# A change to a kernel

A Trainium2 kernel in raw Bass for eight cores. Each change is traced through the code before it is run; then its result is given, and at the end why.

## The inputs

From the reference program:

~~~python
kernel_name = 'mk_prb_d1_jaxref_1024_3e473a'
def setup_inputs(seed: int = 0):
    np.random.seed(seed)
    _w = jnp.asarray
    def _L0_attn_setup():
        import jax, jax.numpy as jnp
        import numpy as np
        B, N, D = (8, 2048, 1024)
        key = jax.random.key(seed)
        k1, k2, k3, k4 = jax.random.split(key, 4)
        data = jax.random.normal(k1, (B, N, D), dtype=jnp.float32)
        W1 = jax.random.normal(k2, (1, D), dtype=jnp.float32) * 0.02
        b1 = jnp.zeros((D,), dtype=jnp.float32)
        W2 = jax.random.normal(k3, (2 * D, D), dtype=jnp.float32) * 0.02
        return {'data': data, 'W1': W1, 'b1': b1, 'W2': W2}
    _L0_attn_in = _L0_attn_setup()
    def _L0_ffn_setup():
        import jax, jax.numpy as jnp
        import numpy as np
        D_MODEL, D_FF, RANK = (1024, 4096, 256)
        B, S = (4, 4096)
        key = jax.random.key(seed)
        ks = jax.random.split(key, 7)
        return {'x': jax.random.normal(ks[0], (B, S, D_MODEL), dtype=jnp.float32), 'U1': jax.random.normal(ks[1], (D_MODEL, RANK), dtype=jnp.float32) * 0.02, 'V1': jax.random.normal(ks[2], (RANK, D_FF), dtype=jnp.float32) * 0.02, 'b1': jnp.zeros((D_FF,), dtype=jnp.float32), 'U2': jax.random.normal(ks[3], (D_FF, RANK), dtype=jnp.float32) * 0.02, 'V2': jax.random.normal(ks[4], (RANK, D_MODEL), dtype=jnp.float32) * 0.02, 'b2': jnp.zeros((D_MODEL,), dtype=jnp.float32)}
    _L0_ffn_in = _L0_ffn_setup()
    _d = {
        "L0_attn_data": _L0_attn_in["data"],
        "L0_attn_W1": _L0_attn_in["W1"],
        "L0_attn_b1": _L0_attn_in["b1"],
        "L0_attn_W2": _L0_attn_in["W2"],
        "L0_ffn_U1": _L0_ffn_in["U1"],
        "L0_ffn_V1": _L0_ffn_in["V1"],
        "L0_ffn_b1": _L0_ffn_in["b1"],
        "L0_ffn_U2": _L0_ffn_in["U2"],
        "L0_ffn_V2": _L0_ffn_in["V2"],
        "L0_ffn_b2": _L0_ffn_in["b2"],
    }
    _x0 = _d["L0_attn_data"]
    _d["L0_attn_data"] = jax.random.normal(jax.random.fold_in(jax.random.key(seed), 1), (16, 2048, 1024), dtype=_x0.dtype)
    del _x0
    return _d
~~~

## The kernel

This version passes the check below. Parts that the changes do not touch are left out, as marked.

~~~python
import numpy as np
import ml_dtypes
import concourse.bass as bass
import concourse.mybir as mybir
from contextlib import ExitStack
from concourse.bass_utils import run_bass_kernel_spmd
from concourse.alu_op_type import AluOpType
F32 = mybir.dt.float32
BF16 = mybir.dt.bfloat16
I32 = mybir.dt.int32
AFT = mybir.ActivationFunctionType
AX = mybir.AxisListType
MUL, ADD, SUB, MAX, MIN = (AluOpType.mult, AluOpType.add, AluOpType.subtract,
                           AluOpType.max, AluOpType.min)
NB = 2
SEQ = 2048
D = 1024
DC = 8
NT = 4
LAG = 3
ZCAP = 30.0
SCALES = ((0, 1), (1, 2), (2, 3), (3, 4), (4, 5), (5, 6), (6, 8), (8, 10), (10, 12), (12, 14), (14, 16))
FACTORS = ((0, 4), (4, 6), (6, 8), (8, 12), (12, 16))
VAR_MIN = 1e-5 * 1e-12 / D / (1.0 - 1e-12 / D)
def ring_table():
    order = []
    for b in range(NB):
        order += [("sim", b, i, k) for i in range(16) for k in range(i // 4 + 1)]
        order += [("P", b, t, rc) for t in range(NT) for rc in range(2)]
        for t in range(NT):
            order += [("H", b, t, fc) for fc in range(32)]
            order += [("out", b, i, h) for i in range(4 * t, 4 * t + 4) for h in range(2)]
    at, freed, before = {}, [0] * 4, [None] * 4
    for n, key in enumerate(order):
        bank = n % 4
        at[key] = (bank, n // 4 + 1, before[bank])
        if key[0] == "out":
            _, b, i, h = key
            before[bank] = ("out", 2 * (16 * b + i) + h + 1)
        else:
            freed[bank] += 1
            before[bank] = ("s_free", freed[bank])
    return at
def below_width(i, k):
    return 512 if k < i // 4 else (i % 4) * 128
def chunk_numbers():
    at, n, m, upto = {}, 0, 0, []
    for b in range(NB):
        for i in range(16):
            for k in range(i // 4 + 1):
                has = below_width(i, k) > 0
                at[b, i, k] = (n, m if has else None, upto[n - 4] if n >= 4 else 0)
                n, m = n + 1, m + has
                upto.append(m)
    return at
def build_program():
    nc = bass.Bass("TRN2", target_bir_lowering=False)
    es = ExitStack()
    x = nc.dram_tensor("x", [NB, SEQ, D], F32, kind="ExternalInput")
    W1 = nc.dram_tensor("W1", [128, 8], F32, kind="ExternalInput")
    b1 = nc.dram_tensor("b1", [128, 8], F32, kind="ExternalInput")
    W2 = nc.dram_tensor("W2", [2 * D, D], F32, kind="ExternalInput")
    U1 = nc.dram_tensor("U1", [D, 256], F32, kind="ExternalInput")
    V1 = nc.dram_tensor("V1", [256, 4096], F32, kind="ExternalInput")
    fb1 = nc.dram_tensor("fb1", [128, 32], F32, kind="ExternalInput")
    U2 = nc.dram_tensor("U2", [4096, 256], F32, kind="ExternalInput")
    V2 = nc.dram_tensor("V2", [256, D], F32, kind="ExternalInput")
    b2 = nc.dram_tensor("b2", [1, D], F32, kind="ExternalInput")
    idb = nc.dram_tensor("idb", [128, 128], BF16, kind="ExternalInput")
    out = nc.dram_tensor("out", [NB, SEQ, D], F32, kind="ExternalOutput")
    def sb(name, shape, dt=F32):
        return es.enter_context(nc.sbuf_tensor(name, shape, dt))
    def ps(name, shape, dt=F32):
        return es.enter_context(nc.psum_tensor(name, shape, dt))
    def sem(name):
        return es.enter_context(nc.semaphore("sem_" + name))
# ... lines 77 to 84 left out
    xntok = [sb(f"xntok{i}", [128, 1024], BF16) for i in range(2)]
    hb = sb("hb", [128, 4 * 512], BF16)
    pT = [sb(f"pT{i}", [128, 2 * 512], BF16) for i in range(4)]
    b2b = sb("b2b", [128, 1024])
    bc = sb("bc", [128, 2048])
    identbf = sb("identbf", [128, 128], BF16)
    onesf = sb("onesf", [128, 128])
    w1c = sb("w1c", [128, 8])
    b1c = sb("b1c", [128, 8])
    fb1c = sb("fb1c", [128, 32])
    bnout = sb("bnout", [128, 4 * 12])
    mv = [sb(f"mv{i}", [128, 16 * 2]) for i in range(2)]
    a2 = sb("a2", [128, 32])
# ... lines 98 to 103 left out
    scaled = [sb(f"scaled{i}", [128, 512]) for i in range(4)]
    cpart = sb("cpart", [128, 64])
    csum = sb("csum", [128, 16])
    tiny = sb("tiny", [128, 2])
    rcol = rs[:, :].rearrange("p (i s) -> p i s", s=2)
    acc = cf[:, :].bitcast(F32)
    hbf = [hb[:, i * 512:(i + 1) * 512] for i in range(4)]
    qT = hb[:, 0:1024]
    slots = [stage[:, i * 1024:(i + 1) * 1024] for i in range(12)]
    z32 = [slots[6 + q] for q in range(4)]
    zb = [stage[:, (10 * 2 + q) * 512:(10 * 2 + q + 1) * 512].bitcast(BF16) for q in range(4)]
    sbank = [ps(f"s{i}", [128, 512]) for i in range(4)]
    qbank = [ps(f"q{i}", [128, 512]) for i in range(2)]
    tbank = [ps(f"tb{i}", [128, 512]) for i in range(2)]
    tbf = [t[:, :].bitcast(BF16) for t in tbank]
# ... lines 119 to 124 left out
    u2_in = sem("u2_in")
# ... lines 126 to 137 left out
    rb_copied = sem("rb_copied")
    xn_full = [sem(f"xn_full{i}") for i in range(2)]
    tb_full = [sem(f"tb_full{i}") for i in range(2)]
    tb_free = [sem(f"tb_free{i}") for i in range(2)]
    s_full = [sem(f"s_full{i}") for i in range(4)]
    s_free = [sem(f"s_free{i}") for i in range(4)]
    acc_zero = sem("acc_zero")
    scale_done = sem("scale_done")
    acc_done = sem("acc_done")
    row_done = sem("row_done")
    diag_done = sem("diag_done")
    cb_full = [sem(f"cb_full{i}") for i in range(2)]
    cb_copied = sem("cb_copied")
    z_ready = sem("z_ready")
    exp_done = sem("exp_done")
    ln_done = sem("ln_done")
    cf_done = sem("cf_done")
    q_full = [sem(f"q_full{i}") for i in range(2)]
    qc_done = [sem(f"qc_done{i}") for i in range(2)]
# ... lines 157 to 161 left out
    last_stored = sem("last_stored")
    R = ring_table()
    CH = chunk_numbers()
    def slot_of(b, g):
        return xT[(4 * b + g) % 5]
    def tb_use(b, i):
        return 9 * b + i // 2 + 1
    def freed_before(e, key):
        bank, _, prev = R[key]
        if prev is not None:
            what, value = prev
            e.wait_ge(out_done if what == "out" else s_free[bank], value)
    def bank_full(e, key):
        bank, n, _ = R[key]
        e.wait_ge(s_full[bank], n)
        return bank
# ... lines 178 to 183 left out
    def res_slot(n):
        return 2 + n % 4
    def sync_program(e):
        def tile_in(b, i, slot):
            e.dma_start(out=slots[slot], in_=x[b, i * 128:(i + 1) * 128, :]).then_inc(x_full[slot], 16)
        def residual(n):
            if n < 4:
                e.wait_ge(xn_full[0], 16)
            else:
                e.wait_ge(st_done[n % 4], 16 * (n // 4))
            tile_in(n // 16, n % 16, res_slot(n))
# ... lines 195 to 198 left out
        for dst, src in ((w1c, W1), (b1c, b1), (fb1c, fb1)):
            e.dma_start(out=dst[:, :], in_=src[:, :]).then_inc(const_in, 16)
        e.dma_start(out=b2b[:, :], in_=b2bc).then_inc(b2_in, 16)
        for n in range(4):
# ... lines 203 to 227 left out
    def tensor_program(e):
        def transposes(b, i):
            src, bank = xntok[i % 2], i % 2
            e.wait_ge(xn_full[b], i + 1)
            if tb_use(b, i) > 1:
                e.wait_ge(tb_free[bank], tb_use(b, i) - 1)
            for dc in range(DC):
                ins = e.transpose(tbf[bank][:, dc * 128:(dc + 1) * 128],
                                  src[:, dc * 128:(dc + 1) * 128], identbf[:, :])
            ins.then_inc(tb_full[bank], 1)
        def r_rows(b, m):
            j0, j1 = FACTORS[m] if b == 0 else (4 * m, 4 * m + 4)
            e.wait_ge(r_split[b], m + 1)
            if 5 * b + m > 0:
                e.wait_ge(rb_copied, 5 * b + m)
            if b == 1:
                e.wait_ge(qc_done[1], m + 1)
            for j in range(j0, j1):
                for s in range(2):
                    ins = e.matmul(qbank[1][:, (j - j0) * 128:(j - j0 + 1) * 128],
                                   rs[:, 2 * j + s:2 * j + s + 1].to_broadcast([128, 128]),
                                   identbf[:, :], start=(s == 0), stop=(s == 1))
            ins.then_inc(rb_full, 1)
        def sims(b):
            if b == 0:
                transposes(0, 0)
            for i in range(16):
                g = i // 4
                if b == 0:
                    if i in (3, 5, 7, 9, 13):
                        r_rows(0, (3, 5, 7, 9, 13).index(i))
                    if i < 15:
                        transposes(0, i + 1)
                e.wait_ge(tb_free[i % 2], tb_use(b, i))
                own, s_ = slot_of(b, g), i % 4
                for k in range(g + 1):
                    key = ("sim", b, i, k)
# ... lines 265 to 268 left out
                    for dc in range(DC):
                        ins = e.matmul(sbank[bank][:, 0:w],
                                       own[:, dc * 512 + s_ * 128:dc * 512 + (s_ + 1) * 128],
                                       other[:, dc * 512:dc * 512 + w],
                                       start=(dc == 0), stop=(dc == DC - 1))
                    ins.then_inc(s_full[bank], 1)
        def project(b, t, rc):
            key = ("P", b, t, rc)
            bank = R[key][0]
            freed_before(e, key)
            src = slot_of(b, t)
            for dc in range(DC):
                ins = e.matmul(sbank[bank][:, :], u1sb[:, dc * 256 + rc * 128:dc * 256 + (rc + 1) * 128],
                               src[:, dc * 512:(dc + 1) * 512], start=(dc == 0), stop=(dc == DC - 1))
            ins.then_inc(s_full[bank], 1)
        def spread(b, k):
            if k < 2:
                if b == 1:
                    e.wait_ge(qc_done[0], 4)
                e.wait_ge(rb_copied, 5 if b == 0 else 9)
            else:
                e.wait_ge(tb_free[k - 2], 9 * b + 8)
            e.wait_ge(diag_done, 4 * b + k + 1)
            dst, done = ((qbank[0], cb_full[0]), (qbank[1], cb_full[1]),
                         (tbank[0], tb_full[0]), (tbank[1], tb_full[1]))[k]
            e.matmul(dst[:, :], onesf[:, :], acc[:, k * 512:(k + 1) * 512], start=True, stop=True).then_inc(done, 1)
        def hidden(b, t, fc):
            key = ("H", b, t, fc)
            bank = R[key][0]
            freed_before(e, key)
            for rc in range(2):
                ins = e.matmul(sbank[bank][:, :], v1sb[:, rc * 4096 + fc * 128:rc * 4096 + (fc + 1) * 128],
                               pT[t][:, rc * 512:(rc + 1) * 512], start=(rc == 0), stop=(rc == 1))
            ins.then_inc(s_full[bank], 1)
        def q_add(b, t, fc):
            bank = R["H", b, t, fc][0]
            e.wait_ge(s_free[bank], hidden_freed[b, t, fc])
            for rc in range(2):
                ins = e.matmul(qbank[rc][:, :], u2sb[:, fc * 256 + rc * 128:fc * 256 + (rc + 1) * 128],
                               hbf[fc % 4][:, :], start=(fc == 0), stop=(fc == 31))
                if fc == 31:
                    ins.then_inc(q_full[rc], 1)
        def ffn(b, t):
            for rc in range(2):
                bank = R["P", b, t, rc][0]
                e.wait_ge(s_free[bank], project_freed[b, t, rc])
            if b == 0 and t == 0:
                e.wait_ge(v1_in, 64)
            for fc in range(LAG):
                hidden(b, t, fc)
            for fc in range(32):
                if fc + LAG < 32:
                    hidden(b, t, fc + LAG)
                if fc == 0:
                    if t == 0:
                        e.wait_ge(cb_copied, 2 * b + 2)
                        if b == 0:
                            e.wait_ge(u2_in, 64)
                    else:
                        e.wait_ge(qc_done[0], 4 * b + t)
                        e.wait_ge(qc_done[1], 4 * b + t)
                        if b == 0:
                            e.wait_ge(rb_copied, 5 + t)
                q_add(b, t, fc)
        def out_tokens(b, t, i, h):
            key = ("out", b, i, h)
            bank, s_, src = R[key][0], i % 4, slot_of(b, t)
            freed_before(e, key)
            for dc in range(DC):
                e.matmul(sbank[bank][:, :], src[:, dc * 512 + s_ * 128:dc * 512 + (s_ + 1) * 128],
                         w2sb[:, dc * 1024 + h * 512:dc * 1024 + h * 512 + 512],
                         start=(dc == 0), stop=False)
        def out_ranks(b, t, i, h):
            bank, s_ = R["out", b, i, h][0], i % 4
            for rc in range(2):
                e.matmul(sbank[bank][:, :], qT[:, rc * 512 + s_ * 128:rc * 512 + (s_ + 1) * 128],
                         v2sb[:, rc * 1024 + h * 512:rc * 1024 + h * 512 + 512],
                         start=False, stop=False)
        def out_counters(b, t, i, h, dcs):
            bank, s_ = R["out", b, i, h][0], i % 4
            for dc in dcs:
                ins = e.matmul(sbank[bank][:, :], cf[:, dc * 512 + s_ * 128:dc * 512 + (s_ + 1) * 128],
                               w2sb[:, (8 + dc) * 1024 + h * 512:(8 + dc) * 1024 + h * 512 + 512],
                               start=False, stop=(dc == DC - 1))
            if dcs[-1] == DC - 1:
                ins.then_inc(s_full[bank], 1)
        def out_group(b, t):
            first = [(i, h) for i in (4 * t, 4 * t + 1) for h in range(2)]
            for i, h in first:
                out_tokens(b, t, i, h)
            if b == 0:
                transposes(1, 4 * t)
                transposes(1, 4 * t + 1)
            e.wait_ge(qc_done[0], 4 * b + t + 1)
            e.wait_ge(qc_done[1], 4 * b + t + 1)
            for i, h in first:
                out_ranks(b, t, i, h)
# ... lines 366 to 380 left out
        for b in range(NB):
            sims(b)
            if b == 0:
                e.wait_ge(u1_in, 16)
            for t in range(NT):
                project(b, t, 0)
                project(b, t, 1)
                if t in (1, 2):
                    spread(b, 2 * t - 2)
                    spread(b, 2 * t - 1)
            for t in range(NT):
                ffn(b, t)
                if b == 0 and t == 0:
                    e.wait_ge(w2_in, 128)
                    e.wait_ge(v2_in, 16)
                out_group(b, t)
# ... lines 397 to 405 left out
        bank = R[key][0]
        count[bank] += 1
        {"sim": sims_freed, "P": project_freed, "H": hidden_freed}[key[0]][key[1:]] = count[bank]
    def vector_program(e):
        ncol = 0
        def after(ins):
            nonlocal ncol
            ncol += 1
            ins.then_inc(v_col, 1)
            return ncol
        def settle(ins):
            e.wait_ge(v_col, after(ins))
        def stats(b, i, slot, full):
            e.wait_ge(x_full[slot], full)
            o = bnout[:, 12 * (i % 4):12 * (i % 4) + 12]
            e.bn_stats(o[:, 0:6], slots[slot][:, 0:512])
            settle(e.bn_stats(o[:, 6:12], slots[slot][:, 512:1024]))
            e.bn_aggr(mv[b][:, 2 * i:2 * i + 2], o).then_inc(bn_done[b], 1)
        def columns(v, j0, j1, half):
            return v[:, 16 * half + j0:16 * half + j1]
        def moments(b, j0, j1):
            m2 = mv[b][:, :].rearrange("p (i s) -> p i s", s=2)
            return m2[:, j0:j1, 0], m2[:, j0:j1, 1]
        def scale_square(n):
            j0, j1 = SCALES[n]
            _, var = moments(0, j0, j1)
            e.wait_ge(bn_done[0], j1)
            settle(e.tensor_scalar(out=columns(a2, j0, j1, 0), in0=var, scalar1=1e-5, scalar2=None, op0=ADD))
            e.reciprocal(columns(i2, j0, j1, 0), columns(a2, j0, j1, 0)).then_inc(inv_square, 1)
        def r_squared(m):
            j0, j1 = FACTORS[m]
            _, var = moments(0, j0, j1)
            e.wait_ge(inv_square, next(n for n, (_, k) in enumerate(SCALES) if k == j1) + 1)
            settle(e.scalar_tensor_tensor(out=columns(a2, j0, j1, 1), in0=var, scalar=VAR_MIN,
                                          in1=columns(i2, j0, j1, 0), op0=MAX, op1=MUL))
            e.reciprocal(columns(i2, j0, j1, 1), columns(a2, j0, j1, 1)).then_inc(r_square, 1)
        def column_math(t):
# ... lines 443 to 464 left out
            e.scalar_tensor_tensor(out=biasn[1][:, j0:j1], in0=mean, scalar=-1.0, in1=invs,
                                   op0=MUL, op1=MUL).then_inc(stat_done[1], 1)
            split2(r, rcol[:, j0:j1, 0], rcol[:, j0:j1, 1]).then_inc(r_split[1], 1)
        def split2(src, hi, lo):
            settle(e.tensor_copy(hi, src))
            return e.tensor_tensor(out=lo, in0=src, in1=hi, op=SUB)
        def sim_row(b, i):
            g = i // 4
            for k in range(g + 1):
                bank = bank_full(e, ("sim", b, i, k))
                w = 512 if k < g else (i % 4 + 1) * 128
                if k == g:
                    e.wait_ge(rb_copied, copied_for(b, i))
                n, _, before = CH[b, i, k]
                if before:
                    e.wait_ge(scale_done, before)
                e.scalar_tensor_tensor(out=hbf[n % 4][:, 0:w], in0=sbank[bank][:, 0:w], scalar=0.0,
                                       in1=bc[:, k * 512:k * 512 + w], op0=MAX, op1=MUL,
                                       accum_out=cpart[:, 4 * i + k:4 * i + k + 1]).then_inc(s_free[bank], 1)
        def copied_for(b, i):
            return 9 if b == 1 else next(m for m, (_, j1) in enumerate(FACTORS) if i < j1) + 1
        def row_total(b, g):
            bank = R["sim", b, 4 * g + 3, g][0]
            e.wait_ge(s_free[bank], sims_freed[b, 4 * g + 3, g])
            e.tensor_reduce(out=csum[:, 4 * g:4 * g + 4], in_=cpart[:, 16 * g:16 * g + 16].rearrange(
                "p (i k) -> p i k", k=4), op=ADD, axis=AX.X).then_inc(row_done, 1)
        def row_counters(b):
            e.wait_ge(row_done, 4 * b + 4)
            settle(e.tensor_tensor(out=csum[:, :], in0=csum[:, :], in1=columns(nr[b], 0, 16, 1), op=MUL))
        def diagonal(b, k):
            e.wait_ge(acc_done, CH[b, 15, k][1] + 1)
            for j in range(4 * k, 4 * k + 4):
                part = acc[:, j * 128:(j + 1) * 128]
                ins = e.scalar_tensor_tensor(out=part, in0=identbf[:, :], scalar=csum[:, j:j + 1], in1=part,
                                             op0=MUL, op1=ADD)
            ins.then_inc(diag_done, 1)
        def counters(b, k):
            part = bc[:, k * 512:(k + 1) * 512]
            if k < 2:
                e.wait_ge(cb_full[k], b + 1)
                e.tensor_copy(part, qbank[k][:, :]).then_inc(cb_copied, 1)
            else:
                e.wait_ge(tb_full[k - 2], 9 * b + 9)
                e.tensor_copy(part, tbank[k - 2][:, :]).then_inc(tb_free[k - 2], 1)
        def soft_in(b, t, q):
            if t < 2:
                e.wait_ge(cb_copied, 2 * b + t + 1)
            else:
                e.wait_ge(tb_free[t - 2], 9 * b + 9)
            n = 4 * (4 * b + t) + q
            if n >= 4:
                e.wait_ge(ln_done, n - 3)
            for j in range(2):
                dc = 2 * q + j
                ins = e.tensor_scalar(out=z32[q][:, j * 512:(j + 1) * 512], in0=bc[:, t * 512:(t + 1) * 512],
                                      scalar1=w1c[:, dc:dc + 1], scalar2=b1c[:, dc:dc + 1], op0=MUL, op1=ADD)
            settle(ins)
            settle(e.tensor_copy(zb[q], z32[q]))
            e.tensor_scalar(out=z32[q], in0=z32[q], scalar1=ZCAP, scalar2=None, op0=MIN).then_inc(z_ready, 1)
        def soft_out(b, t, q):
            e.wait_ge(ln_done, 4 * (4 * b + t) + q + 1)
            c = cf[:, q * 1024:(q + 1) * 1024]
            e.tensor_tensor(out=c, in0=c, in1=zb[q], op=MAX).then_inc(cf_done, 1)
        def normalise(i):
            j = i % 4
            slot = j % 2
            e.wait_ge(x_full[slot], loads_before(i, True))
            e.wait_ge(stat_done[1], i // 4 + 1)
            e.wait_ge(tb_full[i % 2], tb_use(1, i - 2) if i >= 2 else tb_use(0, 14 + i))
            e.tensor_scalar(out=xntok[i % 2][:, :], in0=slots[slot], scalar1=nr[1][:, i:i + 1],
                            scalar2=biasn[1][:, i:i + 1], op0=MUL, op1=ADD).then_inc(xn_full[1], 1)
        def loads_before(i, again):
            g, j = i // 4, i % 4
            return 16 * (2 + 4 * g + (2 if again else 0) + j // 2 + 1)
        def out_tile(b, i):
            n = 16 * b + i
            e.wait_ge(res_ready, n + 1)
            for h in range(2):
                bank = bank_full(e, ("out", b, i, h))
                dst = slots[res_slot(n)][:, h * 512:(h + 1) * 512]
                e.tensor_tensor(out=dst, in0=sbank[bank][:, :], in1=dst, op=ADD).then_inc(out_done, 1)
        def tile_stats(i):
            stats(0, i, i % 12, 16 * (i // 12 + 1))
        e.memset(onesf[:, :], 1.0)
        e.memset(cpart[:, :], 0.0).then_inc(set_done, 1)
        e.wait_ge(set_done, 1)
        for b in range(NB):
            if b == 0:
                for i in range(4):
                    tile_stats(i)
                    scale_square(i)
                r_squared(0)
                tile_stats(4)
                scale_square(4)
                tile_stats(5)
                scale_square(5)
                r_squared(1)
                tile_stats(6)
                sim_row(0, 0)
                sim_row(0, 1)
                sim_row(0, 2)
                tile_stats(7)
                scale_square(6)
                r_squared(2)
                sim_row(0, 3)
                sim_row(0, 4)
                tile_stats(8)
                tile_stats(9)
                scale_square(7)
                sim_row(0, 5)
                tile_stats(10)
                sim_row(0, 6)
                tile_stats(11)
                scale_square(8)
                r_squared(3)
                sim_row(0, 7)
                tile_stats(12)
                sim_row(0, 8)
                tile_stats(13)
                scale_square(9)
                sim_row(0, 9)
                tile_stats(14)
                tile_stats(15)
                scale_square(10)
                r_squared(4)
                for i in range(10, 16):
                    sim_row(0, i)
            else:
                e.memset(acc, 0.0).then_inc(acc_zero, 1)
                for i in range(16):
                    sim_row(1, i)
            for g in range(4):
                row_total(b, g)
            row_counters(b)
            for k in range(4):
                diagonal(b, k)
            for k in range(4):
                counters(b, k)
            if b == 0:
                e.wait_ge(const_in, 48)
            for t in range(NT):
                for q in range(4):
# ... lines 607 to 613 left out
                e.wait_ge(q_full[0], 4 * b + t + 1)
                e.tensor_copy(qT[:, 0:512], qbank[0][:, :]).then_inc(qc_done[0], 1)
                for q in range(4):
                    soft_out(b, t, q)
# ... lines 618 to 622 left out
    def scalar_program(e):
        def transposed(b, i):
            bank, s_ = i % 2, i % 4
            e.wait_ge(tb_full[bank], tb_use(b, i))
            dst = slot_of(b, i // 4)[:, :].rearrange("p (c f) -> p c f", c=8)
            e.copy(dst[:, :, s_ * 128:(s_ + 1) * 128],
                   tbf[bank].rearrange("p (c f) -> p c f", c=8)).then_inc(tb_free[bank], 1)
        def inv_root(n):
            j0, j1 = SCALES[n]
            e.wait_ge(inv_square, n + 1)
            e.activation(out=nr[0][:, j0:j1], in_=i2[:, j0:j1], func=AFT.Sqrt).then_inc(inv_done, 1)
        def r_root(m):
            e.wait_ge(r_square, m + 1)
            j0, j1 = FACTORS[m]
            e.activation(out=nr[0][:, 16 + j0:16 + j1], in_=i2[:, 16 + j0:16 + j1], func=AFT.Sqrt,
                         scale=1.0 / D).then_inc(r_done, 1)
        def normalise(i):
            e.wait_ge(stat_done[0], next(n for n, (j0, j1) in enumerate(SCALES) if i < j1) + 1)
            if i >= 2:
                e.wait_ge(tb_full[i % 2], tb_use(0, i - 2))
            e.activation(out=xntok[i % 2][:, :], in_=slots[i % 12], func=AFT.Identity,
                         scale=nr[0][:, i:i + 1], bias=biasn[0][:, i:i + 1]).then_inc(xn_full[0], 1)
        def r_copy(b, m):
            j0, j1 = FACTORS[m] if b == 0 else (4 * m, 4 * m + 4)
            e.wait_ge(rb_full, 5 * b + m + 1)
            e.copy(bc[:, j0 * 128:j1 * 128], qbank[1][:, 0:(j1 - j0) * 128]).then_inc(rb_copied, 1)
        def below(b, i):
            if b == 0:
                e.wait_ge(r_done, next(m for m, (_, j1) in enumerate(FACTORS) if i < j1) + 1)
            for k in range(i // 4 + 1):
                w = below_width(i, k)
                if w:
                    chunk, n, _ = CH[b, i, k]
                    if n >= 4:
                        e.wait_ge(acc_done, n - 3)
                    e.wait_ge(s_free[R["sim", b, i, k][0]], sims_freed[b, i, k])
                    e.activation(out=scaled[n % 4][:, 0:w], in_=hbf[chunk % 4][:, 0:w], func=AFT.Copy,
                                 scale=nr[b][:, 16 + i:17 + i]).then_inc(scale_done, 1)
        def projected(b, t):
            for rc in range(2):
                bank = bank_full(e, ("P", b, t, rc))
                e.copy(pT[t][:, rc * 512:(rc + 1) * 512], sbank[bank][:, :]).then_inc(s_free[bank], 1)
        def soft(b, t, q):
            n = 4 * (4 * b + t) + q
            e.wait_ge(z_ready, n + 1)
            e.activation(out=z32[q], in_=z32[q], func=AFT.Exp).then_inc(exp_done, 1)
            e.wait_ge(exp_done, n + 1)
            e.activation(out=cf[:, q * 1024:(q + 1) * 1024], in_=z32[q], func=AFT.Ln,
                         bias=1.0).then_inc(ln_done, 1)
        def gelu_table():
            e.activation(out=tiny[:, 1:2], in_=tiny[:, 0:1], func=AFT.Gelu_apprx_tanh)
        e.dma_start(out=identbf[:, :], in_=idb[:, :]).then_inc(ident_in, 16)
        e.wait_ge(set_done, 1)
        e.activation(out=tiny[:, 0:1], in_=onesf[:, 0:1], func=AFT.Copy)
        inv_root(0)
        normalise(0)
        inv_root(1)
        normalise(1)
        inv_root(2)
        transposed(0, 0)
# ... lines 683 to 689 left out
        normalise(4)
        transposed(0, 3)
        inv_root(5)
        r_copy(0, 0)
        normalise(5)
        transposed(0, 4)
        r_root(1)
        below(0, 1)
        below(0, 2)
        transposed(0, 5)
        inv_root(6)
        normalise(6)
        r_copy(0, 1)
        below(0, 3)
        below(0, 4)
        r_root(2)
        transposed(0, 6)
        normalise(7)
        below(0, 5)
        r_copy(0, 2)
        transposed(0, 7)
        inv_root(7)
        normalise(8)
        below(0, 6)
        transposed(0, 8)
        normalise(9)
        below(0, 7)
        r_root(3)
        transposed(0, 9)
        inv_root(8)
        normalise(10)
        below(0, 8)
        transposed(0, 10)
        r_copy(0, 3)
        normalise(11)
        below(0, 9)
        transposed(0, 11)
        inv_root(9)
        normalise(12)
        below(0, 10)
        transposed(0, 12)
        normalise(13)
        below(0, 11)
        transposed(0, 13)
        inv_root(10)
        r_root(4)
        normalise(14)
        below(0, 12)
        transposed(0, 14)
        normalise(15)
        r_copy(0, 4)
        below(0, 13)
        transposed(0, 15)
        below(0, 14)
        below(0, 15)
        gelu_table()
        e.wait_ge(const_in, 48)
        for b in range(NB):
            if b == 1:
                e.wait_ge(r_split[1], 4)
                for i in range(16):
                    below(1, i)
            for t in range(NT):
                projected(b, t)
            for t in range(NT):
                for fc in range(32):
                    bank = bank_full(e, ("H", b, t, fc))
                    e.activation(out=hbf[fc % 4][:, :], in_=sbank[bank][:, :], func=AFT.Gelu_apprx_tanh,
                                 bias=fb1c[:, fc:fc + 1]).then_inc(s_free[bank], 1)
                e.wait_ge(q_full[1], 4 * b + t + 1)
                e.copy(qT[:, 512:1024], qbank[1][:, :]).then_inc(qc_done[1], 1)
                for q in range(4):
                    soft(b, t, q)
# ... lines 763 to 768 left out
    def gpsimd_program(e):
        def bias(n):
            j0, j1 = SCALES[n]
            m2 = mv[0][:, :].rearrange("p (i s) -> p i s", s=2)
            minus = biasn[0][:, j0:j1]
            e.wait_ge(bn_done[0], j1)
            e.tensor_scalar(out=minus, in0=m2[:, j0:j1, 0], scalar1=-1.0, scalar2=None,
                            op0=MUL).then_inc(mean_minus, 1)
            e.wait_ge(mean_minus, n + 1)
            e.wait_ge(inv_done, n + 1)
            e.tensor_tensor(out=minus, in0=minus, in1=nr[0][:, j0:j1], op=MUL).then_inc(stat_done[0], 1)
        def r_parts(m):
            j0, j1 = FACTORS[m]
            r = nr[0][:, 16 + j0:16 + j1]
            e.wait_ge(r_done, m + 1)
            e.tensor_copy(rcol[:, j0:j1, 0], r).then_inc(p_split, 1)
            e.wait_ge(p_split, m + 1)
            e.tensor_tensor(out=rcol[:, j0:j1, 1], in0=r, in1=rcol[:, j0:j1, 0], op=SUB).then_inc(r_split[0], 1)
        def add_below(b, i):
            if i == 1:
                e.wait_ge(acc_zero, b + 1)
            for k in range(i // 4 + 1):
                w = below_width(i, k)
                if w:
                    n = CH[b, i, k][1]
                    e.wait_ge(scale_done, n + 1)
                    part = acc[:, k * 512:k * 512 + w]
                    if (b, i, k) in acc_before:
                        e.wait_ge(acc_done, acc_before[b, i, k])
                    e.tensor_tensor(out=part, in0=part, in1=scaled[n % 4][:, 0:w], op=ADD).then_inc(acc_done, 1)
        def load_u1():
            e.dma_start(out=u1sb[:, :].rearrange("p (c r) -> p c r", c=8), in_=u1v).then_inc(u1_in, 16)
        def load_v1(j):
            c, hh = j // 2, j % 2
            e.dma_start(out=v1sb[:, c * 4096 + hh * 2048:c * 4096 + (hh + 1) * 2048],
                        in_=v1v[:, c, hh * 2048:(hh + 1) * 2048]).then_inc(v1_in, 16)
        def load_u2(j):
            e.dma_start(out=u2sb[:, j * 2048:(j + 1) * 2048].rearrange("p (c r) -> p c r", c=8),
                        in_=u2v[:, 8 * j:8 * (j + 1), :]).then_inc(u2_in, 16)
        def load_w2(j):
            e.dma_start(out=w2sb[:, j * 2048:(j + 1) * 2048].rearrange("p (c r) -> p c r", c=2),
                        in_=w2v[:, 2 * j:2 * (j + 1), :]).then_inc(w2_in, 16)
        e.memset(acc, 0.0).then_inc(acc_zero, 1)
        for n in range(4):
            bias(n)
        r_parts(0)
        bias(4)
        bias(5)
        r_parts(1)
        bias(6)
        add_below(0, 1)
        add_below(0, 2)
        add_below(0, 3)
        r_parts(2)
        add_below(0, 4)
        load_u1()
        bias(7)
        add_below(0, 5)
        load_v1(0)
        load_v1(1)
        add_below(0, 6)
        load_v1(2)
        load_v1(3)
        add_below(0, 7)
        r_parts(3)
        bias(8)
        add_below(0, 8)
        load_u2(0)
        load_u2(1)
        add_below(0, 9)
        bias(9)
        load_u2(2)
        load_u2(3)
        add_below(0, 10)
        load_w2(0)
        load_w2(1)
        add_below(0, 11)
        bias(10)
        r_parts(4)
        load_w2(2)
        load_w2(3)
        add_below(0, 12)
        load_w2(4)
        load_w2(5)
        add_below(0, 13)
        load_w2(6)
        load_w2(7)
        add_below(0, 14)
        e.dma_start(out=v2sb[:, :].rearrange("p (c r) -> p c r", c=2), in_=v2v).then_inc(v2_in, 16)
        add_below(0, 15)
        e.wait_ge(b2_in, 16)
        def add_b2(n):
            slot = res_slot(n)
            e.wait_ge(x_full[slot], 16 * ((2 if slot < 4 else 1) + n // 4 + 1))
            e.tensor_tensor(out=slots[slot], in0=slots[slot], in1=b2b[:, :], op=ADD).then_inc(res_ready, 1)
        add_b2(0)
        add_b2(1)
# ... lines 866 to 874 left out
        for k in range(4):
            e.wait_ge(st_done[k], 16 * (7 if k == 3 else 8))
    with nc.Block() as block:
        @block.tensor
        def _(e):
            tensor_program(e)
        @block.vector
        def _(e):
            vector_program(e)
        @block.scalar
        def _(e):
            scalar_program(e)
        @block.gpsimd
        def _(e):
            gpsimd_program(e)
        @block.sync
        def _(e):
            sync_program(e)
# ... lines 893 to 897 left out
    def h(a):
        a = np.asarray(a)
        assert a.dtype == np.float32, a.dtype
        return a
# ... lines 902 to 919 left out
~~~

## The check

Each version is built for the chip and then run in the instruction-level simulator with its race detector on. The run must end, and the outputs must be finite and agree with the reference within bounds. A version can fail by a data race, a semaphore race, a deadlock, NaN or inf, wrong values, a read of memory that it has not written, or a refusal by the build. The simulator fills memory that was never written with NaN and refuses most reads of bytes that still belong to an earlier tile.

## Change 1, to the kernel above

~~~diff
--- before.py
+++ after.py
@@ -19,7 +19,10 @@
 NT = 4
 LAG = 3
 ZCAP = 30.0
-SCALES = ((0, 1), (1, 2), (2, 3), (3, 4), (4, 5), (5, 6), (6, 8), (8, 10), (10, 12), (12, 14), (14, 16))
+SCALES = tuple((i, i + 1) for i in range(8)) + ((8, 10), (10, 12), (12, 14), (14, 16))
+ROW_AT = (3, 5, 7, 9, 12)
+SPREAD_AT = (4, 5, 8, 9)
+SIM_BUFS = 12
 FACTORS = ((0, 4), (4, 6), (6, 8), (8, 12), (12, 16))
 VAR_MIN = 1e-5 * 1e-12 / D / (1.0 - 1e-12 / D)
 def ring_table():
@@ -49,7 +52,7 @@
         for i in range(16):
             for k in range(i // 4 + 1):
                 has = below_width(i, k) > 0
-                at[b, i, k] = (n, m if has else None, upto[n - 4] if n >= 4 else 0)
+                at[b, i, k] = (n, m if has else None, upto[n - SIM_BUFS] if n >= SIM_BUFS else 0)
                 n, m = n + 1, m + has
                 upto.append(m)
     return at
@@ -88,7 +91,7 @@
     b2b = sb("b2b", [128, 1024])
     bc = sb("bc", [128, 2048])
     identbf = sb("identbf", [128, 128], BF16)
-    onesf = sb("onesf", [128, 128])
+    onesb = sb("onesb", [128, 128], BF16)
     w1c = sb("w1c", [128, 8])
     b1c = sb("b1c", [128, 8])
     fb1c = sb("fb1c", [128, 32])
@@ -109,6 +112,8 @@
     acc = cf[:, :].bitcast(F32)
     hbf = [hb[:, i * 512:(i + 1) * 512] for i in range(4)]
     qT = hb[:, 0:1024]
+    simbuf = hbf + [p[:, h * 512:(h + 1) * 512] for p in pT for h in range(2)]
+    halves = [[v[:, :].bitcast(BF16)[:, s * 512:(s + 1) * 512] for s in range(2)] for v in scaled]
     slots = [stage[:, i * 1024:(i + 1) * 1024] for i in range(12)]
     z32 = [slots[6 + q] for q in range(4)]
     zb = [stage[:, (10 * 2 + q) * 512:(10 * 2 + q + 1) * 512].bitcast(BF16) for q in range(4)]
@@ -145,9 +150,7 @@
     scale_done = sem("scale_done")
     acc_done = sem("acc_done")
     row_done = sem("row_done")
-    diag_done = sem("diag_done")
-    cb_full = [sem(f"cb_full{i}") for i in range(2)]
-    cb_copied = sem("cb_copied")
+    sum_split = sem("sum_split")
     z_ready = sem("z_ready")
     exp_done = sem("exp_done")
     ln_done = sem("ln_done")
@@ -165,7 +168,9 @@
     def slot_of(b, g):
         return xT[(4 * b + g) % 5]
     def tb_use(b, i):
-        return 9 * b + i // 2 + 1
+        return 10 * b + i // 2 + 1
+    def spread_use(b, k):
+        return 10 * b + 8 + k // 2 + 1
     def freed_before(e, key):
         bank, _, prev = R[key]
         if prev is not None:
@@ -254,8 +259,8 @@
             for i in range(16):
                 g = i // 4
                 if b == 0:
-                    if i in (3, 5, 7, 9, 13):
-                        r_rows(0, (3, 5, 7, 9, 13).index(i))
+                    if i in ROW_AT:
+                        r_rows(0, ROW_AT.index(i))
                     if i < 15:
                         transposes(0, i + 1)
                 e.wait_ge(tb_free[i % 2], tb_use(b, i))
@@ -282,16 +287,12 @@
                                src[:, dc * 512:(dc + 1) * 512], start=(dc == 0), stop=(dc == DC - 1))
             ins.then_inc(s_full[bank], 1)
         def spread(b, k):
-            if k < 2:
-                if b == 1:
-                    e.wait_ge(qc_done[0], 4)
-                e.wait_ge(rb_copied, 5 if b == 0 else 9)
-            else:
-                e.wait_ge(tb_free[k - 2], 9 * b + 8)
-            e.wait_ge(diag_done, 4 * b + k + 1)
-            dst, done = ((qbank[0], cb_full[0]), (qbank[1], cb_full[1]),
-                         (tbank[0], tb_full[0]), (tbank[1], tb_full[1]))[k]
-            e.matmul(dst[:, :], onesf[:, :], acc[:, k * 512:(k + 1) * 512], start=True, stop=True).then_inc(done, 1)
+            bank = k % 2
+            e.wait_ge(tb_free[bank], spread_use(b, k) - 1)
+            e.wait_ge(sum_split, 4 * b + k + 1)
+            for part in range(2):
+                ins = e.matmul(tbank[bank][:, :], onesb[:, :], halves[k][part], start=(part == 0), stop=(part == 1))
+            ins.then_inc(tb_full[bank], 1)
         def hidden(b, t, fc):
             key = ("H", b, t, fc)
             bank = R[key][0]
@@ -320,15 +321,14 @@
                 if fc + LAG < 32:
                     hidden(b, t, fc + LAG)
                 if fc == 0:
-                    if t == 0:
-                        e.wait_ge(cb_copied, 2 * b + 2)
-                        if b == 0:
-                            e.wait_ge(u2_in, 64)
-                    else:
+                    if 4 * b + t > 0:
                         e.wait_ge(qc_done[0], 4 * b + t)
                         e.wait_ge(qc_done[1], 4 * b + t)
-                        if b == 0:
-                            e.wait_ge(rb_copied, 5 + t)
+                    e.wait_ge(rb_copied, 5 + t if b == 0 else 9)
+                    if 4 * b + t == 0:
+                        e.wait_ge(u2_in, 64)
+                if t == 0 and fc in SPREAD_AT:
+                    spread(b, SPREAD_AT.index(fc))
                 q_add(b, t, fc)
         def out_tokens(b, t, i, h):
             key = ("out", b, i, h)
@@ -385,9 +385,6 @@
             for t in range(NT):
                 project(b, t, 0)
                 project(b, t, 1)
-                if t in (1, 2):
-                    spread(b, 2 * t - 2)
-                    spread(b, 2 * t - 1)
             for t in range(NT):
                 ffn(b, t)
                 if b == 0 and t == 0:
@@ -478,7 +475,7 @@
                 n, _, before = CH[b, i, k]
                 if before:
                     e.wait_ge(scale_done, before)
-                e.scalar_tensor_tensor(out=hbf[n % 4][:, 0:w], in0=sbank[bank][:, 0:w], scalar=0.0,
+                e.scalar_tensor_tensor(out=simbuf[n % SIM_BUFS][:, 0:w], in0=sbank[bank][:, 0:w], scalar=0.0,
                                        in1=bc[:, k * 512:k * 512 + w], op0=MAX, op1=MUL,
                                        accum_out=cpart[:, 4 * i + k:4 * i + k + 1]).then_inc(s_free[bank], 1)
         def copied_for(b, i):
@@ -491,26 +488,29 @@
         def row_counters(b):
             e.wait_ge(row_done, 4 * b + 4)
             settle(e.tensor_tensor(out=csum[:, :], in0=csum[:, :], in1=columns(nr[b], 0, 16, 1), op=MUL))
-        def diagonal(b, k):
-            e.wait_ge(acc_done, CH[b, 15, k][1] + 1)
-            for j in range(4 * k, 4 * k + 4):
-                part = acc[:, j * 128:(j + 1) * 128]
-                ins = e.scalar_tensor_tensor(out=part, in0=identbf[:, :], scalar=csum[:, j:j + 1], in1=part,
-                                             op0=MUL, op1=ADD)
-            ins.then_inc(diag_done, 1)
+        def whole_sums(b):
+            def part(k):
+                return bc[:, k * 512:(k + 1) * 512]
+            own = identbf[:, :].unsqueeze(1).to_broadcast([128, 4, 128])
+            for k in range(4):
+                ins = e.tensor_tensor(out=part(k).rearrange("p (j f) -> p j f", j=4), in0=own,
+                                      in1=csum[:, 4 * k:4 * k + 4].unsqueeze(2).to_broadcast([128, 4, 128]),
+                                      op=MUL)
+            settle(ins)
+            for k in range(4):
+                e.wait_ge(acc_done, CH[b, 15, 3][1] + 1)
+                ins = e.tensor_tensor(out=part(k), in0=part(k), in1=acc[:, k * 512:(k + 1) * 512], op=ADD)
+            settle(ins)
+            for k in range(4):
+                ins = e.tensor_copy(halves[k][0], part(k))
+            settle(ins)
+            for k in range(4):
+                e.tensor_tensor(out=halves[k][1], in0=part(k), in1=halves[k][0], op=SUB).then_inc(sum_split, 1)
         def counters(b, k):
-            part = bc[:, k * 512:(k + 1) * 512]
-            if k < 2:
-                e.wait_ge(cb_full[k], b + 1)
-                e.tensor_copy(part, qbank[k][:, :]).then_inc(cb_copied, 1)
-            else:
-                e.wait_ge(tb_full[k - 2], 9 * b + 9)
-                e.tensor_copy(part, tbank[k - 2][:, :]).then_inc(tb_free[k - 2], 1)
+            e.wait_ge(tb_full[k % 2], spread_use(b, k))
+            e.tensor_copy(bc[:, k * 512:(k + 1) * 512], tbank[k % 2][:, :]).then_inc(tb_free[k % 2], 1)
         def soft_in(b, t, q):
-            if t < 2:
-                e.wait_ge(cb_copied, 2 * b + t + 1)
-            else:
-                e.wait_ge(tb_free[t - 2], 9 * b + 9)
+            e.wait_ge(tb_free[t % 2], spread_use(b, t))
             n = 4 * (4 * b + t) + q
             if n >= 4:
                 e.wait_ge(ln_done, n - 3)
@@ -545,7 +545,7 @@
                 e.tensor_tensor(out=dst, in0=sbank[bank][:, :], in1=dst, op=ADD).then_inc(out_done, 1)
         def tile_stats(i):
             stats(0, i, i % 12, 16 * (i // 12 + 1))
-        e.memset(onesf[:, :], 1.0)
+        e.memset(onesb[:, :], 1.0)
         e.memset(cpart[:, :], 0.0).then_inc(set_done, 1)
         e.wait_ge(set_done, 1)
         for b in range(NB):
@@ -560,33 +560,34 @@
                 scale_square(5)
                 r_squared(1)
                 tile_stats(6)
+                scale_square(6)
                 sim_row(0, 0)
                 sim_row(0, 1)
                 sim_row(0, 2)
                 tile_stats(7)
-                scale_square(6)
+                scale_square(7)
                 r_squared(2)
                 sim_row(0, 3)
                 sim_row(0, 4)
                 tile_stats(8)
                 tile_stats(9)
-                scale_square(7)
+                scale_square(8)
                 sim_row(0, 5)
                 tile_stats(10)
+                tile_stats(11)
+                scale_square(9)
+                r_squared(3)
                 sim_row(0, 6)
-                tile_stats(11)
-                scale_square(8)
-                r_squared(3)
+                tile_stats(12)
                 sim_row(0, 7)
-                tile_stats(12)
+                tile_stats(13)
+                scale_square(10)
                 sim_row(0, 8)
-                tile_stats(13)
-                scale_square(9)
-                sim_row(0, 9)
                 tile_stats(14)
                 tile_stats(15)
-                scale_square(10)
+                scale_square(11)
                 r_squared(4)
+                sim_row(0, 9)
                 for i in range(10, 16):
                     sim_row(0, i)
             else:
@@ -596,8 +597,7 @@
             for g in range(4):
                 row_total(b, g)
             row_counters(b)
-            for k in range(4):
-                diagonal(b, k)
+            whole_sums(b)
             for k in range(4):
                 counters(b, k)
             if b == 0:
@@ -656,7 +656,7 @@
                     if n >= 4:
                         e.wait_ge(acc_done, n - 3)
                     e.wait_ge(s_free[R["sim", b, i, k][0]], sims_freed[b, i, k])
-                    e.activation(out=scaled[n % 4][:, 0:w], in_=hbf[chunk % 4][:, 0:w], func=AFT.Copy,
+                    e.activation(out=scaled[n % 4][:, 0:w], in_=simbuf[chunk % SIM_BUFS][:, 0:w], func=AFT.Copy,
                                  scale=nr[b][:, 16 + i:17 + i]).then_inc(scale_done, 1)
         def projected(b, t):
             for rc in range(2):
@@ -673,7 +673,7 @@
             e.activation(out=tiny[:, 1:2], in_=tiny[:, 0:1], func=AFT.Gelu_apprx_tanh)
         e.dma_start(out=identbf[:, :], in_=idb[:, :]).then_inc(ident_in, 16)
         e.wait_ge(set_done, 1)
-        e.activation(out=tiny[:, 0:1], in_=onesf[:, 0:1], func=AFT.Copy)
+        e.activation(out=tiny[:, 0:1], in_=onesb[:, 0:1], func=AFT.Copy)
         inv_root(0)
         normalise(0)
         inv_root(1)
@@ -693,56 +693,57 @@
         r_copy(0, 0)
         normalise(5)
         transposed(0, 4)
+        inv_root(6)
+        normalise(6)
         r_root(1)
+        transposed(0, 5)
+        inv_root(7)
+        normalise(7)
+        r_copy(0, 1)
+        transposed(0, 6)
+        r_root(2)
+        inv_root(8)
+        normalise(8)
+        transposed(0, 7)
+        normalise(9)
+        r_copy(0, 2)
         below(0, 1)
         below(0, 2)
-        transposed(0, 5)
-        inv_root(6)
-        normalise(6)
-        r_copy(0, 1)
+        transposed(0, 8)
         below(0, 3)
         below(0, 4)
-        r_root(2)
-        transposed(0, 6)
-        normalise(7)
+        inv_root(9)
+        r_root(3)
+        normalise(10)
+        transposed(0, 9)
         below(0, 5)
-        r_copy(0, 2)
-        transposed(0, 7)
-        inv_root(7)
-        normalise(8)
+        normalise(11)
+        transposed(0, 10)
+        inv_root(10)
+        r_copy(0, 3)
         below(0, 6)
-        transposed(0, 8)
-        normalise(9)
+        normalise(12)
+        transposed(0, 11)
+        inv_root(11)
+        r_root(4)
         below(0, 7)
-        r_root(3)
-        transposed(0, 9)
-        inv_root(8)
-        normalise(10)
         below(0, 8)
-        transposed(0, 10)
-        r_copy(0, 3)
-        normalise(11)
+        normalise(13)
+        transposed(0, 12)
         below(0, 9)
-        transposed(0, 11)
-        inv_root(9)
-        normalise(12)
         below(0, 10)
-        transposed(0, 12)
-        normalise(13)
+        r_copy(0, 4)
+        normalise(14)
+        transposed(0, 13)
         below(0, 11)
-        transposed(0, 13)
-        inv_root(10)
-        r_root(4)
-        normalise(14)
+        normalise(15)
+        transposed(0, 14)
+        gelu_table()
         below(0, 12)
-        transposed(0, 14)
-        normalise(15)
-        r_copy(0, 4)
+        transposed(0, 15)
         below(0, 13)
-        transposed(0, 15)
         below(0, 14)
         below(0, 15)
-        gelu_table()
         e.wait_ge(const_in, 48)
         for b in range(NB):
             if b == 1:
@@ -809,51 +810,54 @@
             e.dma_start(out=w2sb[:, j * 2048:(j + 1) * 2048].rearrange("p (c r) -> p c r", c=2),
                         in_=w2v[:, 2 * j:2 * (j + 1), :]).then_inc(w2_in, 16)
         e.memset(acc, 0.0).then_inc(acc_zero, 1)
-        for n in range(4):
-            bias(n)
+        bias(0)
+        bias(1)
+        bias(2)
+        bias(3)
         r_parts(0)
         bias(4)
         bias(5)
         r_parts(1)
         bias(6)
+        bias(7)
+        r_parts(2)
+        bias(8)
         add_below(0, 1)
         add_below(0, 2)
+        load_u1()
         add_below(0, 3)
-        r_parts(2)
         add_below(0, 4)
-        load_u1()
-        bias(7)
+        bias(9)
+        r_parts(3)
+        load_v1(0)
         add_below(0, 5)
-        load_v1(0)
         load_v1(1)
+        bias(10)
         add_below(0, 6)
         load_v1(2)
+        bias(11)
+        r_parts(4)
+        add_below(0, 7)
         load_v1(3)
-        add_below(0, 7)
-        r_parts(3)
-        bias(8)
         add_below(0, 8)
         load_u2(0)
+        add_below(0, 9)
         load_u2(1)
-        add_below(0, 9)
-        bias(9)
+        add_below(0, 10)
         load_u2(2)
+        add_below(0, 11)
         load_u2(3)
-        add_below(0, 10)
         load_w2(0)
+        add_below(0, 12)
         load_w2(1)
-        add_below(0, 11)
-        bias(10)
-        r_parts(4)
         load_w2(2)
         load_w2(3)
-        add_below(0, 12)
+        add_below(0, 13)
         load_w2(4)
         load_w2(5)
-        add_below(0, 13)
+        add_below(0, 14)
         load_w2(6)
         load_w2(7)
-        add_below(0, 14)
         e.dma_start(out=v2sb[:, :].rearrange("p (c r) -> p c r", c=2), in_=v2v).then_inc(v2_in, 16)
         add_below(0, 15)
         e.wait_ge(b2_in, 16)
~~~

### Trace

1. The diff, in order.
   - `SCALES` becomes eight single tiles plus four pairs, so 12 entries. `ROW_AT`, `SPREAD_AT` and `SIM_BUFS = 12` are new.
   - `chunk_numbers` takes its reuse wait from chunk n-12.
   - `onesf` (fp32) becomes `onesb` (bf16).
   - `simbuf` is the four `hbf` slices plus eight `pT` halves. `halves` is `scaled` viewed as bf16.
   - `diag_done`, `cb_full` and `cb_copied` go, and `sum_split` comes. `tb_use` steps by 10 per batch, and `spread_use` is new.
   - PE: `r_rows(0, 4)` moves to i=12. `spread` uses `tbank` only and is issued inside `ffn` at t=0.
   - VectorE: `sim_row` writes `simbuf`, `whole_sums` replaces `diagonal`, `counters` and `soft_in` wait on `tb_free`, and the batch 0 order changes.
   - ScalarE: the batch 0 order changes.
   - GpSimd: the batch 0 order changes.

2. `SCALES` indices. Tiles 0..7 map to n=0..7, tiles 8,9 to 8, 10,11 to 9, 12,13 to 10, 14,15 to 11. `r_squared(m)` looks up j1 = 4, 6, 8, 12, 16 and gets waits of 4, 6, 8, 10, 12 on `inv_square`. VectorE issues `scale_square` 3, 5, 7, 9, 11 before the matching `r_squared`, so each wait can be met. GpSimd issues `bias(0)` to `bias(11)`, each once.

3. `simbuf` reuse. Row g contributes g+1 chunks, so a batch has 40 chunks, of which 36 have a below part. Chunk 12 (row 8, k=0) reuses `simbuf[0]` and waits for `scale_done` >= `upto[0]` = 0, which is skipped; chunk 0 has width 0 below and no ScalarE reader. Chunk 13 waits `upto[1]` = 1, the read of chunk 1. Chunk 39 waits `upto[27]`. Batch 1 starts at chunk 40, in `simbuf[4]`, the first half of `pT[0]`. Could PE still read `pT[0]` for `hidden(0, ...)`? VectorE waits on `s_full` from a sim matmul that PE issues after all of batch 0, and the Trainium skill's TensorE page states that matmuls complete in program order. That closes it.

4. `halves` and `whole_sums`. `CH[0, 15, 3][1] + 1` is 36, the full count of GpSimd adds in batch 0, and 72 in batch 1. So `scaled` is idle before `tensor_copy(halves[k][0], part(k))`, and `acc` is complete before it is read. A 512-element fp32 buffer holds 1024 bf16, which fits two 512 halves. Each dependent stage is parted by `settle`. PE reads after `sum_split` reaches 4b+k+1.

5. `tbank` counts. Batch 0 transposes are uses 1..8 of each bank, spreads are 9 and 10. `spread(0, 0)` waits `tb_free[0]` >= 8, and `spread(0, 2)` waits 9, given by `counters(0, 0)`. `transposes(1, 0)` waits tb_use(1,0)-1 = 10, after both copies. The q banks no longer carry spreads; `ffn` waits `qc_done` and `rb_copied`, 5 for b=0, t=0. Those numbers agree.

6. The batch 0 start-up as queues. VectorE, up to its first sim row, issues tiles 0..6, `scale_square` 0..6, `r_squared(0)` and `r_squared(1)`, then `sim_row(0, 0)`, which waits `rb_copied` >= 1. PE reaches `r_rows(0, 0)` at i=3, after `transposes(0, 3)`. It waits `r_split[0]` >= 1, from `r_parts(0)`.
   ScalarE lines 683 to 689 are left out; they lie between `transposed(0, 0)` and `normalise(4)`, and are taken to hold the first `r_root`. After them come `normalise(4)`, `transposed(0, 3)`, `inv_root(5)`, `r_copy(0, 0)`, `normalise(5)`, `transposed(0, 4)`. `inv_root(5)` needs `inv_square` 6, which VectorE gives. `normalise(5)` needs `stat_done[0]` 6, from `bias(5)`, which on GpSimd follows `r_parts(0)` and `bias(4)`. So ScalarE gets past `transposed(0, 4)`.

7. Next on ScalarE the new lines are `inv_root(6)`, `normalise(6)`, and only then `r_root(1)`. Does `normalise(6)` get its statistic without `r_root(1)`? It waits on `stat_done[0], next(n for n, (j0, j1) in enumerate(SCALES) if i < j1) + 1`. For i=6 the entry is (6, 7), n=6, so the wait is for 7. `stat_done[0]` is incremented only by `bias`, in GpSimd, once per call, so the seventh increment is `bias(6)`.

8. GpSimd's order is `bias(4)`, `bias(5)`, `r_parts(1)`, `bias(6)`. `r_parts(1)` begins with `e.wait_ge(r_done, m + 1)`, that is r_done >= 2. In the printed code `r_done` is incremented by `r_root` alone: `r_root(0)` gives 1, and the printed `r_root(1)` gives 2. `r_root(1)` stands behind `normalise(6)` on ScalarE.
   So ScalarE waits for `bias(6)`, GpSimd waits in front of `bias(6)` for `r_root(1)`, and each program runs its waits in order. That is a closed cycle.

9. Could the unseen ScalarE lines already hold a second `r_root`? The printed `r_root(1)` is itself the one for m=1, and nothing printed needs a duplicate. In the earlier order `r_root(1)` came directly after `transposed(0, 4)`, with `normalise(6)` several lines later, so `r_parts(1)` was met first and `bias(6)` followed. The moved `normalise(6)` reverses this. VectorE's `r_squared(1)` is early in both versions and does not help, since it feeds `r_root(1)`, which is never reached.

10. Remaining places, briefly. `r_root(2)` precedes `normalise(8)`, and GpSimd has `bias(7)`, `r_parts(2)`, `bias(8)`: that order is consistent. `r_root(3)` precedes `normalise(10)`, but `bias(9)` comes before `r_parts(3)` and is followed by `bias(10)` after it; `normalise(10)` needs only `bias(9)`. `r_root(4)` comes after `inv_root(11)` and `normalise(12)`, and `bias(11)` precedes `r_parts(4)`, so nothing circles there. Only the m=1 pair does.

11. Operands. `e.matmul` with `onesb` and a bf16 half is bf16 by bf16 into a full fp32 bank. The broadcast `identbf` and `csum` views keep the partition in dim 0. No refusal by the build appears from these lines.

12. Weighing. The buffer, bank and count changes hold up. The cycle of step 8 does not depend on timing: ScalarE stops at `normalise(6)` and GpSimd at `r_parts(1)`, before any batch 0 row beyond the first few can be finished. PE then stalls on `transposes(0, 6)` for `xn_full[0]` 7, if not sooner. The forecast is a hang early in batch 0.

Verdict before the run: it deadlocks (chance of passing: 3 in 100).

### Result

The version deadlocked.

~~~text
DeadlockException: Deadlock detected!
simulate(): machine quiescent with 5 timeline(s) still parked — deadlock:
  Core 0: ACT waits for PL, PL waits for ACT.
  Core 0: ACT is stuck at I-5549 (EventSemaphore, just before kernel.py:643): sem_stat_done0 (Sem128) is 6 and must be >= 7. PL I-6637 (TensorTensor, kernel.py:780) would add 1, but comes 8 instructions after I-6629, where PL is stuck; 5 more instructions would add to it.
  Core 0: PL is stuck at I-6629 (EventSemaphore, just before kernel.py:785): sem_r_done (Sem127) is 1 and must be >= 2. ACT I-5553 (Activation, kernel.py:637) would add 1, but comes 4 instructions after I-5549, where ACT is stuck; 3 more instructions would add to it.
  Core 0: SP is stuck at I-7060 (EventSemaphore, just before kernel.py:193): sem_xn_full0 (Sem134) is 6 and must be >= 16. ACT I-5551 (Activation, kernel.py:643) would add 1, but comes 2 instructions after I-5549, where ACT is stuck; 9 more instructions would add to it.
  Core 0: PE is stuck at I-170 (EventSemaphore, just before kernel.py:252): sem_r_split0 (Sem130) is 1 and must be >= 2. PL I-6632 (TensorTensor, kernel.py:787) would add 1, but comes 3 instructions after I-6629, where PL is stuck; 3 more instructions would add to it.
  Core 0: DVE is stuck at I-4322 (EventSemaphore, just before kernel.py:478): sem_rb_copied (Sem133) is 1 and must be >= 2. ACT I-5562 (TensorCopy, kernel.py:648) would add 1, but comes 13 instructions after I-5549, where ACT is stuck; 7 more instructions would add to it.
~~~

## Trying a fix

Step 8 found this cycle. ACT at `sem_stat_done0` 6 of 7 is `normalise(6)` awaiting `bias(6)`; PL at `sem_r_done` 1 of 2 is `r_parts(1)` awaiting `r_root(1)`. A repair must issue `r_root(1)` before `normalise(6)`; that mends the moved line itself and leaves GpSimd's order alone.

~~~diff
--- before.py
+++ after.py
@@ -695,6 +695,6 @@
         transposed(0, 4)
         inv_root(6)
+        r_root(1)
         normalise(6)
-        r_root(1)
         transposed(0, 5)
         inv_root(7)
~~~

`r_root(1)` needs only `r_squared(1)`, which VectorE issues before `scale_square(6)`, so ScalarE reaches it; `r_parts(1)` and `bias(6)` then follow, and `normalise(6)` gets its seventh count. Following the later batch 0 queues shows no further cycle. The risk is what the hang hid: the split sums in `halves`, the shared `tbank` counts, the `pT` reuse in batch 1, and left-out lines. The printed counts agree, so a pass is likely. Chance of passing: 88 in 100.

The patched version failed with a data race.

~~~text
RaceCondition: Single-core race (core 0)
WRITE(pT0) without proper synchronization with prior op READ(pT0) which is Activation instruction #322, but this WRITE is only synchronized with Activation instructions through #321.
Prior Instruction I-6235 : ACT Activation out=[dt.float32@scaled0_set:[[512, 128], [1, 512]]] in=[dt.bfloat16@pT0_set:[[1024, 128], [1, 512]], 0, dt.float32@nr1_set+31:[[32, 128], [1, 1]], 0] func=ActivationFunctionType.Copy  update:S[sem_scale_done]++1
Current Instruction I-6246 : ACT TensorCopy out=[dt.bfloat16@pT0_set:[[1024, 128], [1, 512]]] in=[dt.float32@s0_set:[[512, 128], [1, 512]]]  update:S[sem_s_free0]++1
~~~

### A second try, on top of the first

The first fault is gone: batch 0 ran through, and a race that the hang hid now shows. Change 1 puts sim chunks into `pT` through `simbuf`. In batch 1 row 15, `CH[1, 15, 0]` is chunk 76, 76 % 12 = 4, the first half of `pT[0]`, with below number 68. `below` reads it (#322), then `projected(1, 0)` overwrites it on ACT. The last `below`, number 71, waits `acc_done` 68, which covers reads through 67 (#321) only. In batch 0 the last `pT` read is number 31, which the last wait, `acc_done` 32, just covers. Numbers 68 to 71 read both `pT[0]` and `pT[1]`, so `projected` must first wait for the whole batch's `scale_done`, 36 or 72. That one line covers every half.

~~~diff
--- before.py
+++ after.py
@@ -660,4 +660,5 @@
                                  scale=nr[b][:, 16 + i:17 + i]).then_inc(scale_done, 1)
         def projected(b, t):
+            e.wait_ge(scale_done, CH[b, 15, 3][1] + 1)
             for rc in range(2):
                 bank = bank_full(e, ("P", b, t, rc))
~~~

All 36 or 72 increments come from ACT instructions issued before `projected`, and none of those waits for a `P` bank, so the wait ends and orders every `pT` read before the copies. It adds no buffer or count. Remaining risk sits in the rest of batch 1: the second use of `halves`, `tb_free` counts 18 to 20 and the final values. These follow the pattern that batch 0 already ran, so a pass is likely. Chance of passing: 90 in 100.

The patched version passed the check.

The run confirms both edits together; the wait in `projected` was not run without the moved `r_root(1)`, and the patched version was not run on a chip. The wait cures the race but asks for slightly more than needed: in batch 1 `pT[0]` is free at 70, and in batch 0 the earlier `acc_done` wait already covers its reads. The first forecast's "a pass is likely" failed on exactly that `pT` reuse. The first try's "A repair must issue `r_root(1)` before `normalise(6)`" is too strong: by the printed code, `bias(6)` ahead of `r_parts(1)` on GpSimd would also open this cycle, since `inv_root(6)` stands before `normalise(6)`. That order was not run.

## Why change 1 failed

The rule is in the code: an engine's program passes its waits in order, so two queues that each wait for something behind the other's wait never move. In the first kernel `r_root(1)` came right after `transposed(0, 4)`, ahead of `normalise(6)`, which protected GpSimd's unchanged order of `r_parts(1)` before `bias(6)`.

The second fault has its own rule: between two compute instructions on one engine, program order does not satisfy the detector that an earlier read has ended before a later write of the same bytes. A wait on a count that the read raises, or that follows from it, or an explicit drain has to stand between them. In the first kernel the sim chunks lived in `hbf` alone, so `below` never read `pT`.

A chip would hang on the cycle too: the debugging page of the Trainium skill lists an unsatisfiable set of semaphore waits among the usual causes of a hang. For the second fault the message shows only that the detector found no ordering; it does not show a wrong value, on a chip or in the simulator.

The trace in hindsight. The forecast was right. Steps 7 and 8 decided it. Step 1's "`counters` and `soft_in` wait on `tb_free`" is false for `counters`, which waits on `tb_full` and raises `tb_free`; step 5 uses it rightly. Step 12 names a later stop for PE than the run shows, "stalls on `transposes(0, 6)` for `xn_full[0]` 7": at i=5 `r_rows(0, 1)` comes first, and PE holds there with `r_split[0]` at 1 of 2, so its "if not sooner" is what happened. Step 6 rested on left-out lines for the first `r_root`; `sem_r_done` at 1 settles that, and step 9's doubt about a second unseen `r_root`. Step 3 tested `pT` only against PE's reads, not against `projected` writing it behind ScalarE's own `below` reads. The first try's run, once past the hang, failed there, so step 12's "The buffer, bank and count changes hold up" is refuted for the buffers. The patched version has a `scale_done` wait in `projected` at that place, which plays no part in the cycle. Step 3's "Row g contributes g+1 chunks" is true of each row of group g = i // 4, not of row g; its count of 40 is right.

To carry over. When a change reorders one engine's hand-written sequence or splits a table that sets its wait values, pair each moved wait with the engine that feeds it, and check that nothing ahead of that increment waits for a line now behind the moved wait. When it lends a buffer to a second use, check the last read of that use against the next write in every batch, on the same engine too.
